# A change to a kernel

A Trainium2 kernel in raw Bass. Each change is traced through the code before it is run; then its result is given, and at the end why.

## The inputs

From the reference program:

~~~python
kernel_name = 'mk_macaron_d2_jaxref_r8_a1fea6'
~~~

The reference program's inputs, by name, type and shape:

~~~text
L0_attn_x: float32 [2, 1024, 128]
L0_attn_Wq: float32 [128, 128]
L0_attn_bq: float32 [128]
L0_attn_Wk: float32 [128, 128]
L0_attn_bk: float32 [128]
L0_attn_Wv: float32 [128, 1024]
L0_attn_bv: float32 [1024]
L0_attn_gamma: float32 [128]
L0_attn_beta: float32 [128]
L0_ffn_W_r: float32 [128, 128]
L0_ffn_W_k: float32 [128, 128]
L0_ffn_W_v: float32 [128, 128]
L0_ffn_mu_r: float32 [128]
L0_ffn_mu_k: float32 [128]
L1_attn_Wq: float32 [128, 128]
L1_attn_Wk: float32 [128, 128]
L1_attn_Wv: float32 [128, 128]
L1_attn_Wbeta: float32 [8, 128]
L1_attn_bbeta: float32 [8]
L1_attn_Walpha: float32 [8, 128]
L1_attn_balpha: float32 [8]
L1_attn_Wo: float32 [128, 128]
L1_attn_bo: float32 [128]
L1_ffn_Wr: float32 [128, 16]
L1_ffn_br: float32 [16]
L1_ffn_W1: float32 [16, 128, 128]
L1_ffn_b1: float32 [16, 128]
L1_ffn_g1: float32 [16, 128]
L1_ffn_be1: float32 [16, 128]
L1_ffn_W2: float32 [16, 128, 128]
L1_ffn_b2: float32 [16, 128]
~~~

## The kernel

This version passes the check below. Parts that the changes do not touch are left out, as marked.

~~~python
from contextlib import ExitStack
import concourse.bass as bass
from concourse import mybir
F32 = mybir.dt.float32
BF16 = mybir.dt.bfloat16
I32 = mybir.dt.int32
ACT = mybir.ActivationFunctionType
ALU = mybir.AluOpType
AX = mybir.AxisListType
P = 128
B, S = 2, 1024
NT = B * S // P
TB = NT // B
NH, DK = 8, 16
NE = 16
# ... lines 16 to 19 left out
PAD = 8
WCOLS = {}
_at = 0
for _name, _n in (("ffn_r", P), ("ffn_k", P), ("ffn_v", P), ("att_q", P), ("att_k", P),
                  ("lin_qkvab", 3 * P + 2 * NH), ("lin_o", P), ("router", NE), ("mu_r", 1), ("mu_k", 1),
                  ("gamma", 1), ("beta", 1), ("bq", 1), ("bk", 1), ("g1", NE), ("be1", NE)):
    WCOLS[_name] = (_at, _n)
    _at += _n
# ... lines 28 to 34 stand in the diff
RCOLS = {}
_at = 0
for _name, _n in (("bv", NH * P), ("bo", P), ("ab", 2 * NH), ("br", NE)):
# ... lines 38 to 40 left out
def build(nc, A):
    with ExitStack() as ctx:
        def sb(name, shape, dt=F32):
            return ctx.enter_context(nc.sbuf_tensor(name, shape, dt))
        def sem(name):
            return ctx.enter_context(nc.semaphore(name))
        x = sb("x", [P, NT, P])
        xl = sb("xl", [P, NT, P])
        xt = sb("xt", [P, B, PAD + S])
# ... lines 50 to 52 left out
        w1 = sb("w1", [P, NE, P])
        w2 = sb("w2", [P, NE, P])
        wvs = sb("wvs", [P, P])
# ... lines 56 to 66 stand in the diff
        onesb = sb("onesb", [P, P], BF16)
        route = sb("route", [P, 1712])
        identb = sb("identb", [P, P], BF16)
# ... lines 70 to 72 left out
        smalli = sb("smalli", [P, 2, 64], I32)
        nhalf = sb("nhalf", [P, TB])
        arena = sb("arena", [P, 32128])
# ... lines 76 to 82 stand in the diff
        zerof = zerob[:, :].bitcast(F32)
# ... lines 84 to 86 left out
        def cc(name):
            a, n = CCOLS[name]
            return cst[:, a:a + n]
# ... lines 90 to 102 left out
        def route_f(at, *shape):
            n = 1
            for d in shape:
                n *= d
            v = route[:, at:at + n]
            names = "abcd"[:len(shape)]
            if len(shape) == 1:
                return v
            return v.rearrange("p (" + " ".join(names) + ") -> p " + " ".join(names),
                               **{k: d for k, d in zip(names, shape)})
        def arena_b(at, *shape):
            n = 1
            for d in shape:
                n *= d
            v = arena[:, at:at + n // 2].bitcast(BF16)
            names = "abcd"[:len(shape)]
            return v.rearrange("p (" + " ".join(names) + ") -> p " + " ".join(names),
                               **{k: d for k, d in zip(names, shape)})
        s_x = [sem(f"x_loaded{half}") for half in range(B)]
        s_w = sem("weights_loaded")
        s_mix = sem("expert_weights_loaded")
        s_out = sem("out_stored")
# ... lines 125 to 132 stand in the diff
        s_get, s_ge = sem("g1_be1_turned"), sem("g1_be1_in")
# ... lines 134 to 136 left out
        class Steps:
            def __init__(self, eng, s):
                self.eng, self.s, self.n = eng, s, 0
            def mark(self, ins):
                ins.then_inc(self.s, 1)
                self.n += 1
                return self.n
            def step(self, ins):
                self.eng.wait_ge(self.s, self.mark(ins))
            def advance(self, chain):
                if chain.last:
                    self.eng.wait_ge(self.s, chain.last)
                chain.last = next(chain.steps, None)
                return chain.last is None
            def finish(self, chain):
                while not self.advance(chain):
                    pass
# ... lines 154 to 158 left out
        class Chain:
            def __init__(self, steps):
                self.steps, self.last = steps, 0
# ... lines 162 to 164 left out
        def bc(ap, shape):
            return ap.to_broadcast(shape)
# ... lines 167 to 175 left out
        class Raw:
            tp, xt = sem("raw_turned"), sem("raw_in")
# ... lines 178 to 180 left out
        def rsqrt(vs, out, v, n, at=12, ti=0):
# ... lines 182 to 190 left out
        STATS_DONE, VARIANCE_DONE, ROOT_DONE = 20, 7, 8
        def norm_pool_root(pool, n, half):
            k = ROOTS.index((n, half))
            pool.wait_ge(Norm.var, k + 1)
            r = rstd[:, TB * half:TB * (half + 1)]
            nc.gpsimd.tensor_tensor(r, small[:, 6, 0:TB], nhalf[:, :], ALU.pow).then_inc(Norm.root, 1)
        def norm_vector_stats(dve, vs, n, half, double, apply=True):
            lo, hi = TB * half, TB * (half + 1)
            for t in range(lo, hi):
                ins = nc.vector.bn_stats(stat[:, t, :], x[:, t, :])
                if t % 2 and t < hi - 1:
                    yield 0
            yield vs.mark(ins)
            me, mo = stat[:, lo:hi, 1], stat[:, lo:hi, 4]
            ve, vo = stat[:, lo:hi, 2], stat[:, lo:hi, 5]
            d, d2, v, v2 = (small[:, i, 0:TB] for i in (4, 5, 6, 7))
            scale, eps = (1.0 + EPS, EPS * EPS / (1.0 + EPS)) if double else (1.0, EPS)
            nc.vector.tensor_tensor(d, me, mo, ALU.subtract)
            nc.vector.scalar_tensor_tensor(out=v2, in0=ve, scalar=P * eps, in1=vo, op0=ALU.add, op1=ALU.add)
            yield vs.mark(nc.vector.tensor_tensor(mean[:, lo:hi], me, mo, ALU.add))
            nc.vector.tensor_scalar(mean[:, lo:hi], mean[:, lo:hi], 0.5, None, ALU.mult)
            yield vs.mark(nc.vector.scalar_tensor_tensor(out=d2, in0=d, scalar=0.25 * scale, in1=d, op0=ALU.mult, op1=ALU.mult))
            r = rstd[:, lo:hi]
            made = nc.vector.scalar_tensor_tensor(out=v, in0=v2, scalar=scale / P, in1=d2, op0=ALU.mult, op1=ALU.add)
            if (n, half) in ROOTS:
                made.then_inc(Norm.var, 1)
                for _ in range(n.lag):
                    yield 0
                dve.wait_ge(Norm.root, ROOTS.index((n, half)) + 1)
            else:
                yield vs.mark(made)
                yield from rsqrt(vs, r, v, TB)
            nc.vector.scalar_tensor_tensor(out=nmr[:, lo:hi], in0=mean[:, lo:hi], scalar=-1.0, in1=r,
                                           op0=ALU.mult, op1=ALU.mult).then_inc(n.stat, 1)
            if not apply:
                return
            for t in range(lo, hi, 2):
                ins = nc.vector.tensor_scalar(xl[:, t, :], x[:, t, :], mean[:, t:t + 1], rstd[:, t:t + 1],
                                              ALU.subtract, ALU.mult)
                if t < hi - 2:
                    yield 0
            ins.then_inc(n.xl_v, 1)
# ... lines 233 to 359 left out
        def ffn_vector_add(dve, vs, f, half, quads=(0, 1)):
# ... lines 361 to 371 left out
        NQ = 4
# ... lines 373 to 457 left out
        def att_tensor_qk(pe, half, i, groups=(0, 1)):
            if half:
                pe.wait_ge(n1.xt_a, n1.turned[1] + 1)
                pe.wait_ge(n1.xt_v, n1.turned[1] + 1)
# ... lines 462 to 484 left out
            return h, 3, K_PARTS, 512 * (what - 1), a_ks[0:96, 0, h, 512 * (what - 1):512 * what]
# ... lines 486 to 492 stand in the diff
            else:
# ... lines 494 to 510 left out
        def att_scalar_part1(act, i):
            act.wait_ge(a.raw, i + 1)
            nc.scalar.activation(two_banks(part_of(0, 3 * i)), ps[:, 2 * i:2 * i + 2, :], ACT.Identity,
                                 bias=att_bias(i)).then_inc(a.p1, 1)
        def att_scalar_f32(act, i):
            act.wait_ge(a.raw, 3 + i)
            nc.scalar.activation(two_banks(a_f1[i]), ps[:, 0:2, :], ACT.Identity, bias=att_bias(i)).then_inc(a.f32, 1)
# ... lines 518 to 549 left out
        def att_sync_back(sp, b, i, quad, first=0):
# ... lines 551 to 699 left out
        def att_vector(dve, vs, between, in_last_octet, copied):
# ... lines 701 to 736 left out
            def out_added(o):
                b, h0, half = octet(o)
                xq = x[:, TB * b + h0:TB * b + h0 + NQ, 64 * half:64 * (half + 1)]
# ... lines 740 to 773 left out
        def att_pool_negmax(pool, gs, octets):
            for o in octets:
# ... lines 776 to 787 left out
                nc.gpsimd.tensor_tensor(parts[:, 2, :], r1, parts[:, 1, :], ALU.subtract).then_inc(a.nm, 1)
# ... lines 789 to 793 left out
        def att_sync_ones(sp, b):
            sp.dma_start(a_ks[96:99, b, :, :].rearrange("p h s -> p (h s)").rearrange("p (a c) -> p a c", c=P),
                         bc(onesb[0:3, :].unsqueeze(1), [3, NH * S // P, P])).then_inc(a.stack[2 * b], 16)
        NTL = 2 * S // P + NE - 1
        NGR = (NTL + 3) // 4
        LEAD = 3
# ... lines 800 to 802 left out
        r_oh = [route_f(256, 2, TB, NE), route_f(512, 2, TB, NE)]
# ... lines 804 to 807 left out
        r_base = route_f(1064, 1 + NE)
# ... lines 809 to 813 left out
        r_e = [route_f(1388 + 32 * b, 4, TB) for b in range(B)]
        r_slot = [route_f(1452 + 16 * b, 2 * TB).bitcast(I32) for b in range(B)]
        r_tab = [route_f(1484 + 32 * b, 32).bitcast(I32) for b in range(B)]
# ... lines 817 to 826 stand in the diff
        t_xt = arena_f(14336, 2, 512)
# ... lines 828 to 831 left out
        TURN_IN_BANKS = (0, 1)
        HIDDEN_BANKS = (2, 3, 4, 5)
        TURN_BANK, OUT_BANK = 6, 7
        FILL_BANK = 2
        class Moe:
            logits, gap, gate = sem("e_logits"), sem("e_logit_gap"), sem("e_gate")
# ... lines 838 to 864 stand in the diff
                pe.wait_ge(Raw.xt, 2 * m.i + 1 + g)
# ... lines 866 to 868 left out
                if 3 in js:
# ... lines 870 to 876 stand in the diff
        def moe_tensor_turn_bases(pe, m):
# ... lines 878 to 880 left out
            pe.transpose(ps[0:NE, bank, 3 * P:4 * P], r_base[:, 1:1 + NE], cc("ident")).then_inc(m.turned, 1)
        def moe_tensor_scales(pe, m):
            bank = m.count_bank
            pe.wait_ge(m.pick, m.i + 1)
# ... lines 885 to 889 left out
        def moe_vector_gap(dve, vs, m):
# ... lines 891 to 898 left out
            rank = bc(cc("rank").unsqueeze(1), full)
# ... lines 900 to 910 left out
            nc.vector.tensor_tensor(d, m1, m2, ALU.subtract).then_inc(m.gap, 1)
            nc.vector.tensor_tensor(r_ohb.rearrange("p (e t) -> p t e", e=NE), r_oh[b][:, 0], r_oh[b][:, 1],
                                    ALU.add).then_inc(m.hot, 1)
        def moe_vector_slots(dve, vs, m):
# ... lines 915 to 937 left out
            yield vs.mark(nc.vector.tensor_tensor(r_end[0:1], bc(cc("tiles")[0:1].unsqueeze(2), full),
                                                  bc(r_base[0:1, 1:1 + NE].unsqueeze(1), full), ALU.is_ge))
# ... lines 940 to 948 stand in the diff
            nc.vector.scalar_tensor_tensor(out=r_hot[0:NE, 0, :], in0=cc("tiles")[0:NE],
                                           scalar=ps[0:NE, bank, 2 * P:2 * P + 1], in1=r_hot[0:NE, 1, :],
                                           op0=ALU.is_ge, op1=ALU.subtract).then_inc(m.pick, 1)
# ... lines 952 to 954 left out
            nc.vector.tensor_scalar(m2, d, -0.25, 0.25, ALU.mult, ALU.add).then_inc(m.gate, 1)
# ... lines 956 to 964 left out
        def moe_pool_send(pool, m, ahead_of={}):
# ... lines 966 to 970 left out
            for k in range(2):
                for j in range(TB):
                    if k * TB + j in ahead_of:
                        ahead_of[k * TB + j]()
# ... lines 975 to 990 stand in the diff
                pool.wait_ge(t.ys[k], 16 * 2 * (i + 1))
            for q in range(4):
                if i:
                    pool.wait_ge(t.yg[q], 64 * i)
                for j in (2 * q, 2 * q + 1):
                    for k in range(2):
                        if 2 * j + k in ahead_of:
                            ahead_of[2 * j + k]()
                        pool.indirect_dma_start(
                            out=t_yg[:, b, k, j, :], out_offset=None, in_=rows_out[b],
                            in_offset=bass.IndirectOffsetOnAxis(ap=r_slot[b][:, k * TB + j:k * TB + j + 1], axis=0))\
                            .then_inc(t.yg[q], 16)
        def moe_sync_load(sp, m, g):
            b, u = m.b, NGR * m.i + g
# ... lines 1005 to 1018 stand in the diff
            k = tiles_in(g)
            act.dma_start(rows_out[b].rearrange("(j p) c -> p j c", p=P)[:, 4 * g:4 * g + k, :],
                          t_y[:, u % 4, 0:k, :]).then_inc(t.ys[u % 4], 16)
# ... lines 1022 to 1029 stand in the diff
            last = u0 + 2 * NGR
            where = {}
            def turn_in(u):
                m, g = pair[(u - u0) // NGR], (u - u0) % NGR
                pe.wait_ge(t.xg[g], 16 * (m.i + 1))
                if u >= u0 + 2:
# ... lines 1036 to 1042 stand in the diff
                if g == 0:
                    pe.wait_ge(m.tab, m.i + 1)
                regs = [pe.alloc_register(f"e{u}_{j}") for j in range(4)]
                pe.load(regs, r_tab[m.b][0:1, 4 * g:4 * g + 4])
                at = [pe.snap(r, min_val=0, max_val=(NE - 1) * P) for r in regs]
                where[u] = regs, at
                pe.wait_ge(t.xtc, u + 1)
                if u >= u0 + 4:
                    pe.wait_ge(t.z, u - 3)
                bank = HIDDEN_BANKS[u % 4]
# ... lines 1053 to 1059 stand in the diff
                    pe.wait_ge(t.ac, u if u < last - 1 else u - 1)
# ... lines 1061 to 1067 stand in the diff
                pe.wait_ge(t.ac, u + 1)
                bank = out_bank(last - u)
                if u == last - 1:
                    pe.wait_ge(t.yc, u - 1)
# ... lines 1072 to 1086 stand in the diff
            pe.wait_ge(pair[0].slot, pair[0].i + 1)
# ... lines 1088 to 1122 stand in the diff
            return TURN_IN_BANKS[1] if left == 2 else OUT_BANK
        def moe_scalar(act, pair, between):
            u0 = NGR * pair[0].i
# ... lines 1126 to 1141 stand in the diff
                                               bias=r_sel[m.b][:, 1, k:k + 1], scale=r_sel[m.b][:, 0, k:k + 1])
# ... lines 1143 to 1168 stand in the diff
            store(last - 4)
# ... lines 1170 to 1176 left out
            store(last - 1)
# ... lines 1178 to 1184 stand in the diff
                ins.then_inc(t.ss, 1)
# ... lines 1186 to 1197 left out
            def scaled(u):
# ... lines 1199 to 1205 stand in the diff
            last = u0 + 2 * NGR - 1
            for u in range(u0 - 1, last + 1, 2):
# ... lines 1208 to 1210 left out
                dve.wait_ge(t.ss, groups[-1] + 1)
# ... lines 1212 to 1218 left out
        def moe_vector_add(dve, vs, m, quarters=range(4)):
            b = m.b
            dve.wait_ge(m.gate, m.i + 1)
            for q in quarters:
                dve.wait_ge(t.yg[q], 64 * (m.i + 1))
                for j in (2 * q, 2 * q + 1):
                    xq = x[:, TB * b + j, :]
# ... lines 1226 to 1228 left out
                for j in (2 * q, 2 * q + 1):
                    xq = x[:, TB * b + j, :]
# ... lines 1231 to 1256 left out
        FRONT_STEPS = {step: (kind, i) for kind, steps in FRONT.items() for i, step in enumerate(steps)}
        KAB = P + NG
        KAB_TILES = ((0, 1, 2), (3, 4, 5), (6, 7))
        FRONT_BANKS = [(4, 5, 6, 7), (6, 7)]
        class l:
            tables = sem("l_rope_tables")
            sums, centred, swapped = sem("l_weight_sums"), sem("l_weights_centred"), sem("l_weights_swapped")
            tp, xt = sem("l_x_turned"), sem("l_x_in")
            gate = sem("l_gates")
            sig, bet, ln = sem("l_sigmoids"), sem("l_beta"), sem("l_ln_beta")
            cum, dec, dqs, dqr = sem("l_sums"), sem("l_decays"), sem("l_query_decay"), sem("l_query_decay_spread")
            kp, kr, kd = sem("l_k_gate_products"), sem("l_k_times_table"), sem("l_k_roped")
# ... lines 1269 to 1279 left out
        def front_in(b, step):
            kind, i = FRONT_STEPS[step]
# ... lines 1282 to 1309 left out
        class LinTensor:
# ... lines 1311 to 1323 left out
            def turn(self, g):
                bank = self.bank("turn", g)
                self.pe.wait_ge(self.m.added, 4 * self.m.i + 2 * g + 2)
                for j in range(4):
                    ins = self.pe.transpose(ps[:, bank, j * P:(j + 1) * P], x[:, TB * self.b + 4 * g + j, :], cc("ident"))
                ins.then_inc(l.tp, 1)
# ... lines 1330 to 1398 left out
                ins.then_inc(l.o, 1)
# ... lines 1400 to 1406 stand in the diff
                                         start=False, stop=(j == 3))
# ... lines 1408 to 1577 left out
                vs.step(nc.vector.tensor_tensor(l_tot[b], l_tot[b], bc(cc("head").unsqueeze(1), [P, TB, NH]), ALU.mult))
# ... lines 1579 to 1632 left out
        def lin_vector(dve, vs, m, n, after, m5):
# ... lines 1634 to 1648 left out
            norms = Chain(norm_vector_stats(dve, vs, n, 1, False, False))
# ... lines 1650 to 1674 left out
            norms = Chain(norm_vector_stats(dve, vs, after, 0, False))
# ... lines 1676 to 1692 left out
            norms = Chain(norm_vector_stats(dve, vs, after, 1, False))
# ... lines 1694 to 1711 left out
        n4 = Norm((8, 9))
        n5 = Norm((10, 11), (8, 9))
        ROOTS = [(n0, 0), (n0, 1), (n1, 0), (n1, 1), (n2, 0), (n3, 0), (n2, 1), (n4, 0), (n4, 1), (n5, 0), (n5, 1)]
        m3 = [Moe(b, b, n3, ((4, 1), (6, 7))[b]) for b in range(B)]
        m5 = [Moe(2 + b, b, n5, (6, 7)) for b in range(B)]
        block = ctx.enter_context(nc.Block())
        @block.sync
        def _(sp):
            for g in range(4):
                sp.dma_start(x[:, 4 * g:4 * g + 4, :],
                             A["x"].rearrange("(t p) d -> p t d", p=P)[:, 4 * g:4 * g + 4, :]).then_inc(s_x[g // 2], 16)
            sp.dma_start(w[:, :], A["wpack"]).then_inc(s_w, 16)
            sp.dma_start(cst[:, :], A["consts"][:, 0:CTOTAL]).then_inc(s_w, 16)
# ... lines 1725 to 1733 stand in the diff
            att_sync_back(sp, 0, 0, 0, 512)
# ... lines 1735 to 1744 left out
            sp.wait_ge(s_set, 2)
            for b in range(B):
                sp.dma_start(rows_in[b].rearrange("(p j) c -> p (j c)", p=P)[:, 0:15 * 256].rearrange("p (a b) -> p a b", b=256),
                             bc(zerof[:, :].unsqueeze(1), [P, 15, 256])).then_inc(s_clean, 16)
# ... lines 1749 to 1753 left out
            sp.dma_start(w1[:, :, :], A["w1"].rearrange("e c f -> c e f")).then_inc(s_mix, 16)
# ... lines 1755 to 1762 stand in the diff
                sp.dma_start(l_rope[:, k, :], A["consts"][:, CTOTAL + 2 * S * k:CTOTAL + 2 * S * (k + 1)]).then_inc(l.tables, 16)
            moe_sync(sp, m3)
            sp.dma_start(l_vp.rearrange("p t h d -> p (t h d)").rearrange("p (a b) -> p a b", b=256),
                         bc(zerof[:, :].unsqueeze(1), [P, 16, 256])).then_inc(l.clear, 16)
            moe_sync(sp, m5)
            out_view = A["out"].rearrange("(t p) d -> p t d", p=P)
            for q in range(8):
                sp.wait_ge(Moe.added, 4 * B + q + 1)
                sp.dma_start(out_view[:, 2 * q:2 * q + 2, :], x[:, 2 * q:2 * q + 2, :]).then_inc(s_out, 16)
            sp.wait_ge(s_out, 128)
        def out_bias_parts(steps):
# ... lines 1774 to 1779 left out
            steps.step(nc.gpsimd.memset(bo3[:, :], 0.0))
            steps.step(nc.gpsimd.tensor_copy(bo3[0:1], parts[0][0:1]))
# ... lines 1782 to 1796 stand in the diff
                                accum_op=ALU.add).then_inc(s_b1row, 16)
        @block.gpsimd
        def _(pool):
            nc.gpsimd.memset(xt[:, :, 0:PAD], 0.0).then_inc(s_set, 1)
            nc.gpsimd.memset(zerob[:, :], 0.0).then_inc(s_set, 1)
            nc.gpsimd.memset(nhalf[:, :], -0.5).then_inc(s_nhalf, 1)
            att_pool_set(pool)
            nc.gpsimd.memset(a_sel[:, :, :], 0.0).then_inc(a.onesv, 1)
# ... lines 1805 to 1811 stand in the diff
            nc.gpsimd.memset(r_run[:, 0:8], 0.0).then_inc(s_set, 1)
            nc.gpsimd.memset(r_base[:, 0:1], 0.0).then_inc(s_set, 1)
            norm_pool_root(pool, n0, 1)
            pool.wait_ge(a.onesv, 3)
# ... lines 1816 to 1829 stand in the diff
            att_pool_negmax(pool, steps, range(6, 7))
            add_bias(pool)
            att_pool_negmax(pool, steps, range(7, NO))
            norm_pool_root(pool, n3, 0)
            norm_pool_root(pool, n2, 1)
# ... lines 1835 to 1841 stand in the diff
            moe_pool_send(pool, m5[1])
            moe_pool_fetch(pool, m5[0])
# ... lines 1844 to 1888 left out
        def vector_between(vs):
            stats = Chain(norm_vector_stats(nc.vector, vs, n2, 0, False))
            first = out_at[3] + 1
            def between(dve, u):
                if u == 3:
                    norm_vector_xt(dve, n1, 1, permuted=True, affine=True)
                if u == 16:
                    att_vector_values(dve, 1)
                if u in (38, 42):
                    att_vector_rest(dve, 1, (u - 38) // 4)
                if u in (46, 50):
                    att_vector_part3(dve, 1, (u - 46) // 4)
                if first <= u:
                    vs.advance(stats)
                if u == len(ring) - 1:
                    vs.finish(stats)
# ... lines 1905 to 1913 left out
        def centre_experts(dve, vs):
# ... lines 1915 to 1918 left out
            nc.vector.tensor_tensor(w1[:, :, :], w1[:, :, :], bc(mw.unsqueeze(2), [P, NE, P]), ALU.subtract).then_inc(s_w1, 1)
        @block.vector
        def _(dve):
            vs = Steps(dve, s_v)
            dve.wait_ge(s_x[0], 32)
            vs.finish(Chain(norm_vector_stats(dve, vs, n0, 0, False)))
            dve.wait_ge(s_x[1], 32)
# ... lines 1926 to 1932 stand in the diff
            ffn_vector_mix(dve, vs, n0, f0, 0)
# ... lines 1934 to 1936 left out
            nc.vector.tensor_reduce(wvs[:, :], arena_f(28672, P, 8), AX.X, ALU.add).then_inc(s_wvs, 1)
# ... lines 1938 to 1948 left out
            norms = Chain(norm_vector_stats(dve, vs, n1, 1, True))
# ... lines 1950 to 1959 left out
            att_vector_values(dve, 0)
# ... lines 1961 to 1967 stand in the diff
            dve.wait_ge(a.stored[3], 48)
            norms = Chain(norm_vector_stats(dve, vs, n2, 1, False))
# ... lines 1970 to 1977 left out
            norms = Chain(norm_vector_stats(dve, vs, n3, 1, False))
# ... lines 1979 to 1984 left out
            vs.finish(norms)
            slots = Chain(moe_vector_slots(dve, vs, m3[1]))
# ... lines 1987 to 1997 stand in the diff
        @block.scalar
        def _(act):
# ... lines 2000 to 2048 left out
        @block.tensor
        def _(pe):
# ... lines 2051 to 2057 stand in the diff
            ffn_tensor_k(pe, f0, 0)
# ... lines 2059 to 2093 left out
            def between_m3(k):
                if k == 0:
                    moe_tensor_turn_bases(pe, m3[1])
# ... lines 2097 to 2102 stand in the diff
                pe.wait_ge(l.dqtc, 2 * B - 1 + g)
# ... lines 2104 to 2114 left out
            def routed_before(g):
                pe.wait_ge(l.y, 3 + g)
                pe.wait_ge(m5[0].pick if g else m5[0].gsel, m5[0].i + 1)
# ... lines 2118 to 2129 left out
            def between_m5(k):
                if k == 0:
                    moe_tensor_turn_bases(pe, m5[1])
# ... lines 2133 to 2138 stand in the diff
        a, n = CCOLS[name]
        c[:, a:a + n] = v
# ... lines 2141 to 2152 left out
    put("rank", NE - np.arange(NE)[None, :])
    put("quarter", (i[:, None] // DK) % 4 == np.arange(4)[None, :])
# ... lines 2155 to 2162 stand in the diff
    import concourse.bacc as _bacc
# ... lines 2164 to 2172 left out
    rows = _np.concatenate([rowv(g["L0_attn_bv"]), rowv(g["L1_attn_bo"]), rowv(g["L1_attn_balpha"]),
# ... lines 2174 to 2179 left out
    A = {k: nc.dram_tensor(f"in_{k}", v.shape, F32, kind="ExternalInput").ap() for k, v in arrays.items()}
    A["out"] = nc.dram_tensor("out_x", (B * S, P), F32, kind="ExternalOutput").ap()
# ... lines 2182 to 2184 left out
~~~

## The check

Each version is built for the chip and then run in the instruction-level simulator with its race detector on. The run must end, and the outputs must be finite and agree with the reference within bounds. A version can fail by a data race, a semaphore race, a deadlock, NaN or inf, wrong values, a read of memory that it has not written, or a refusal by the build. The simulator fills memory that was never written with NaN and refuses most reads of bytes that still belong to an earlier tile. The race detector takes semaphore waits and drains, with what follows from them, as order. Queue order serves between TensorE's matmuls and transposes, except in the row-tile case below; on another engine it does not order a compute instruction's write after an earlier compute instruction's read, whatever the distance. It also counts as data races, when nothing orders them, two engines on one PSUM bank and 32-partition quadrant, reads included; two matmuls from different row tiles of one tiling mode into one bank and quadrant; and two Pool instructions in which different Q7 cores both read or both write the same 16 partitions, the cores being counted from each operand's start partition. A wait on an engine's compute instruction covers its earlier compute instructions. Most reads of SBUF or PSUM bytes last written under another tensor's name are refused, padding included.

## Change 1, to the kernel above

~~~diff
--- before.py
+++ after.py
@@ -28,7 +28,7 @@
 WTOTAL = _at
 CCOLS = {}
 _at = 0
-for _name, _n in (("ident", P), ("causal", P), ("blocks", P), ("rank", NE), ("quarter", 4), ("ones", P), ("head", NH), ("tiles", 32), ("tile", 1), ("pick", 8)):
+for _name, _n in (("ident", P), ("causal", P), ("blocks", P), ("rank", NE), ("quarter", 4), ("ones", P), ("head", NH), ("tiles", 32)):
     CCOLS[_name] = (_at, _n)
     _at += _n
 CTOTAL = _at
@@ -56,11 +56,7 @@
         bvs = sb("bvs", [P, P + 2 * NH])
         b1 = sb("b1", [NE, P])
         b1r = sb("b1r", [NE, P])
-        b2 = sb("b2", [NE, P])
-        b2r = sb("b2r", [NE, P])
-        b2p = sb("b2p", [NE, 3, P], BF16)
-        brow = sb("brow", [24, B, 4, P], BF16)
-        pick = sb("pick", [24, 8, P], BF16)
+        b2d = sb("b2d", [P, TB, P])
         bo3 = sb("bo3", [96, P], BF16)
         ge = sb("ge", [NE, 2, P])
         laterb = sb("laterb", [P, P], BF16)
@@ -76,7 +72,6 @@
         ps = ctx.enter_context(nc.psum_tensor("ps", [P, 8, 512], F32))
         scratch = nc.dram_tensor("att_parts", [B, 2, NH, 3, DK, S], BF16, kind="Internal").ap()
         n_rows = (2 * S // P + NE - 1) * P
-        bias_parts = nc.dram_tensor("bias_parts", [NE, 3, P], BF16, kind="Internal").ap()
         b1_rows = nc.dram_tensor("b1_rows", [NE, P], F32, kind="Internal").ap()
         rows_in = [nc.dram_tensor(f"rows_in{b}", [n_rows, P], F32, kind="Internal").ap() for b in range(B)]
         rows_out = [nc.dram_tensor(f"rows_out{b}", [n_rows, P], F32, kind="Internal").ap() for b in range(B)]
@@ -125,8 +120,8 @@
         s_v = sem("vector_steps")
         s_p = sem("pool_steps")
         s_set = sem("constants_set")
-        s_b2row = sem("b2_rows_stored")
-        s_w10, s_bias = sem("w1_first_rows_loaded"), sem("bias_rows_ready")
+        s_b2z, s_b2d = sem("b2_places_cleared"), sem("b2_places_loaded")
+        s_w10, s_bias = sem("w1_first_rows_loaded"), sem("b1_rows_ready")
         s_b1st, s_b1row = sem("b1_rows_stored"), sem("b1_rows_spread")
         s_w1 = sem("experts_centred")
         s_clean = sem("rows_cleared")
@@ -486,7 +481,7 @@
         def att_tensor_select(pe, i):
             h, first, parts, at, _ = select_of(i)
             if i == 0:
-                pe.wait_ge(s_set, 9)
+                pe.wait_ge(s_set, 8)
             if i < 2:
                 pe.wait_ge(a.r1, 2)
                 pe.wait_ge(a.p3, i + 1)
@@ -817,10 +812,7 @@
         r_sel = [route_f(1548 + 64 * b, 2, 32) for b in range(B)]
         r_slotf = route_f(1676, 2 * TB)
         r_end = arena_f(19520, 32, NE)
-        r_bias = arena_b(20032, 3, P)
-        r_tix = [route_f(1692 + b, 1).bitcast(I32) for b in range(B)]
-        r_te = route_f(1694, NE)
-        r_tc = route_f(1710, 1)
+        r_gt = route_f(0, B, P)
         t_xg = arena_f(0, B, NGR, 4, P)
         t_y = arena_f(8192, 4, 4, P)
         t_yg = arena_f(10240, B, 2, TB, P)
@@ -838,27 +830,40 @@
             hot, count = sem("e_one_hot"), sem("e_counts")
             base, slot, tab = sem("e_bases"), sem("e_slots"), sem("e_tile_table")
             turned, pick = sem("e_bases_turned"), sem("e_tile_one_hot")
-            tix = sem("e_tile_experts")
-            got, rows_got = [sem(f"e_bias_rows{b}") for b in range(B)], [sem(f"e_bias_rows_in{b}") for b in range(B)]
+            gw, gwt, gwc, gb = sem("e_gate_rows"), sem("e_gate_rows_turned"), sem("e_gate_rows_in"), sem("e_b2_by_gates")
             gs, gsel = sem("e_scales_summed"), sem("e_scales_in")
             rows_sent = [sem(f"e_rows_sent{b}") for b in range(B)]
             added = sem("e_x_added")
             def __init__(self, i, b, n, banks):
                 self.i, self.b, self.n = i, b, n
                 self.logit_bank, self.count_bank = banks
-                self.sent, self.bias, self.brow = self.rows_sent[b], self.got[b], self.rows_got[b]
-                self.turn = i // B + 1
+                self.sent = self.rows_sent[b]
                 self.all_sent = 16 * 2 * TB * (i // B + 1)
         class t:
             xg = [sem(f"t_rows_loaded{g}") for g in range(NGR)]
-            xt, xtc = sem("t_rows_turned"), sem("t_rows_in")
-            h, ss = sem("t_hidden"), sem("t_hidden_stats")
-            z, zt, ac = sem("t_normed"), sem("t_normed_turned"), sem("t_gelu")
-            y, yc = sem("t_out"), sem("t_out_copied")
+            made = sem("t_products_of_a_round")
+            xtc, ss = sem("t_rows_in"), sem("t_hidden_stats")
+            z, ac, yc = sem("t_normed"), sem("t_gelu"), sem("t_out_copied")
             ys = [sem(f"t_out_stored{k}") for k in range(4)]
             yg = [sem(f"t_out_gathered{k}") for k in range(4)]
         def tiles_in(g):
             return min(4, NTL - 4 * (g % NGR))
+        ROUNDS = 2 * NGR + 8
+        def in_round(u, lag):
+            c = u % (2 * NGR) + lag
+            return ROUNDS * (u // (2 * NGR)) + max(c + LEAD + 2, 1)
+        def in_tail(u, i):
+            return ROUNDS * (u // (2 * NGR)) + 2 * NGR + 1 + i
+        def turned_in(u):
+            return in_round(u, -LEAD - 2)
+        def hidden_made(u):
+            return in_round(u, -LEAD)
+        def turned(u):
+            left = 2 * NGR - u % (2 * NGR)
+            return in_tail(u, {3: 2, 2: 3, 1: 5}[left]) if left <= 3 else in_round(u, 0)
+        def out_made(u):
+            left = 2 * NGR - u % (2 * NGR)
+            return in_tail(u, {4: 1, 3: 4, 2: 6, 1: 7}[left]) if left <= 4 else in_round(u, 1)
         def moe_tensor_logits(pe, m, groups=(0, 1), js=(0, 1, 2, 3)):
             b = m.b
             for g in groups:
@@ -870,7 +875,7 @@
                     ins.then_inc(m.logits, 1)
         def moe_tensor_count(pe, m):
             bank = m.count_bank
-            pe.wait_ge(s_set, 6)
+            pe.wait_ge(s_set, 5)
             pe.wait_ge(m.hot, m.i + 1)
             pe.matmul(ps[:, bank, 0:P], laterb[:, :], r_ohb[:, :], start=True, stop=True)
             pe.matmul(ps[:, bank, P:2 * P], onesb[:, :], r_ohb[:, :], start=True, stop=True).then_inc(m.count, 1)
@@ -940,9 +945,6 @@
             yield vs.mark(nc.vector.tensor_reduce(r_cnt[0:1], r_end[0:1], AX.X, ALU.add))
             yield vs.mark(nc.vector.tensor_scalar(r_cnt[0:1], r_cnt[0:1], NE - 1.0, None, ALU.min))
             nc.vector.tensor_scalar(r_tab[b][0:1], r_cnt[0:1], float(P), None, ALU.mult).then_inc(m.tab, 1)
-            yield vs.mark(nc.vector.tensor_scalar(r_te[0:32], r_base[0:32, 1:1 + NE], cc("tile")[0:32], None, ALU.is_le))
-            yield vs.mark(nc.vector.tensor_reduce(r_tc[0:32], r_te[0:32], AX.X, ALU.add))
-            nc.vector.tensor_scalar(r_tix[b][0:32], r_tc[0:32], NE - 1.0, None, ALU.min).then_inc(m.tix, 1)
             dve.wait_ge(m.turned, m.i + 1)
             yield vs.mark(nc.vector.tensor_scalar(r_hot[0:NE, 1, :], cc("tiles")[0:NE], ps[0:NE, bank, 3 * P:3 * P + 1], None,
                                                   ALU.is_ge))
@@ -975,16 +977,6 @@
                     pool.indirect_dma_start(
                         out=rows_in[b], out_offset=bass.IndirectOffsetOnAxis(ap=r_slot[b][:, k * TB + j:k * TB + j + 1], axis=0),
                         in_=xl[:, TB * b + j, :], in_offset=None).then_inc(m.sent, 16)
-                if k == m.b:
-                    moe_pool_bias(pool, m)
-        def moe_pool_bias(pool, m):
-            pool.wait_ge(m.tix, m.i + 1)
-            pool.wait_ge(s_b2row, 16)
-            if m.i:
-                pool.wait_ge(Moe.rows_got[1 - m.b], 48 * ((m.i - 1) // B + 1))
-            pool.indirect_dma_start(out=r_bias[0:32].rearrange("p i f -> p (i f)"), out_offset=None,
-                                    in_=bias_parts.rearrange("e i f -> e (i f)"),
-                                    in_offset=bass.IndirectOffsetOnAxis(ap=r_tix[m.b][0:32], axis=0)).then_inc(m.bias, 16)
         def moe_pool_fetch(pool, m, ahead_of={}):
             b, i = m.b, m.i
             for k in range(4):
@@ -1005,14 +997,10 @@
             if g == 0:
                 sp.wait_ge(m.sent, m.all_sent)
             if u >= NGR:
-                sp.wait_ge(t.xt, u - NGR + 1)
+                sp.wait_ge(t.made, turned_in(u - NGR))
             k = tiles_in(g)
             sp.dma_start(t_xg[:, b, g, 0:k, :],
                          rows_in[b].rearrange("(j p) c -> p j c", p=P)[:, 4 * g:4 * g + k, :]).then_inc(t.xg[g], 16)
-        def moe_sync_bias(sp, m):
-            sp.wait_ge(m.bias, 16 * m.turn)
-            for i in range(3):
-                sp.dma_start(brow[8 * i:8 * i + 8, m.b, :, :], r_bias[0:32, i, :]).then_inc(m.brow, 16)
         def moe_scalar_store(act, m, g):
             b, u = m.b, NGR * m.i + g
             act.wait_ge(t.yc, u + 1)
@@ -1022,8 +1010,6 @@
         def moe_sync(sp, pair):
             for m in pair:
                 for g in range(NGR):
-                    if g == (0, 4)[m.b]:
-                        moe_sync_bias(sp, m)
                     moe_sync_load(sp, m, g)
         def moe_tensor(pe, pair, between):
             u0 = NGR * pair[0].i
@@ -1036,7 +1022,7 @@
                     pe.wait_ge(t.xtc, u - 1)
                 for j in range(tiles_in(g)):
                     ins = pe.transpose(ps[:, TURN_IN_BANKS[u % 2], j * P:(j + 1) * P], t_xg[:, m.b, g, j, :], cc("ident"))
-                ins.then_inc(t.xt, 1)
+                return ins
             def hidden(u):
                 m, g = pair[(u - u0) // NGR], (u - u0) % NGR
                 k = tiles_in(g)
@@ -1053,7 +1039,7 @@
                 for j in range(k):
                     ins = pe.matmul(ps[:, bank, j * P:(j + 1) * P], t_xt[:, u % 2, j * P:(j + 1) * P],
                                     w1[:, :, :].rearrange("c e f -> c (e f)")[:, bass.ds(at[j], P)], start=True, stop=True)
-                ins.then_inc(t.h, 1)
+                return ins
             def turn(u):
                 g = (u - u0) % NGR
                 if u > u0 and u != last - 2:
@@ -1061,7 +1047,7 @@
                 pe.wait_ge(t.z, u + 1)
                 for j in range(tiles_in(g)):
                     ins = pe.transpose(ps[:, turn_bank(last - u), j * P:(j + 1) * P], t_z[:, u % 4, j, :], cc("ident"))
-                ins.then_inc(t.zt, 1)
+                return ins
             def out(u):
                 m, g = pair[(u - u0) // NGR], (u - u0) % NGR
                 k = tiles_in(g)
@@ -1072,15 +1058,12 @@
                 elif u >= u0 + 1 and u != last - 2:
                     pe.wait_ge(t.yc, u)
                 regs, at = where.pop(u)
-                if g == 0:
-                    pe.wait_ge(m.brow, 48 * m.turn)
-                pe.matmul(ps[:, bank, :], pick[:, g, :], brow[:, m.b, :, :], start=True, stop=False)
                 for j in range(k):
                     ins = pe.matmul(ps[:, bank, j * P:(j + 1) * P], t_a[:, u % 2, j * P:(j + 1) * P],
-                                    w2[:, :, :].rearrange("c e f -> c (e f)")[:, bass.ds(at[j], P)], start=False, stop=(j == k - 1))
-                ins.then_inc(t.y, 1)
+                                    w2[:, :, :].rearrange("c e f -> c (e f)")[:, bass.ds(at[j], P)], start=True, stop=True)
                 for r in regs:
                     pe.free_register(r)
+                return ins
             def counts_read(m):
                 pe.wait_ge(m.pick, m.i + 1)
                 pe.wait_ge(m.gsel, m.i + 1)
@@ -1088,35 +1071,60 @@
             counts_read(pair[0])
             pe.wait_ge(s_w1, 1)
             turn_in(u0)
+            turn_in(u0 + 1).then_inc(t.made, 1)
             keep_clock(pe, HIDDEN_BANKS[3], 2)
-            hidden(u0)
-            turn_in(u0 + 1)
-            between(0)
-            turn_in(u0 + 2)
-            hidden(u0 + 1)
-            turn_in(u0 + 3)
-            hidden(u0 + 2)
+            for k in range(LEAD):
+                hidden(u0 + k)
+                turn_in(u0 + k + 2).then_inc(t.made, 1)
+                if k == 0:
+                    between(0)
             between(1)
             keep_clock(pe, HIDDEN_BANKS[3], 6)
             pe.wait_ge(pair[1].slot, pair[1].i + 1)
             for u in range(u0, last - LEAD):
                 hidden(u + LEAD)
-                if u + LEAD + 1 < last and u + LEAD + 1 != u0 + NGR:
-                    turn_in(u + LEAD + 1)
-                turn(u)
+                if u + LEAD + 2 < last:
+                    turn_in(u + LEAD + 2)
+                ins = turn(u)
                 if u == u0:
                     counts_read(pair[1])
                 else:
-                    out(u - 1)
-                if u + LEAD + 1 == u0 + NGR:
-                    turn_in(u + LEAD + 1)
-            out(last - LEAD - 1)
-            turn(last - 3)
-            turn(last - 2)
-            out(last - 3)
-            turn(last - 1)
-            out(last - 2)
-            out(last - 1)
+                    ins = out(u - 1)
+                ins.then_inc(t.made, 1)
+            out(last - 4).then_inc(t.made, 1)
+            turn(last - 3).then_inc(t.made, 1)
+            turn(last - 2).then_inc(t.made, 1)
+            out(last - 3).then_inc(t.made, 1)
+            turn(last - 1).then_inc(t.made, 1)
+            out(last - 2).then_inc(t.made, 1)
+            out(last - 1).then_inc(t.made, 1)
+        def moe_tensor_b2(pe, pair):
+            pe.wait_ge(Moe.gw, pair[1].i + 1)
+            pe.wait_ge(s_b2d, 16 * TB)
+            for m in pair:
+                ins = pe.transpose(ps[:, TURN_IN_BANKS[0], m.b * P:(m.b + 1) * P], r_oh[m.b][:, 0].rearrange("p t e -> p (t e)"), cc("ident"))
+            ins.then_inc(Moe.gwt, 1)
+            pe.wait_ge(Moe.gwc, pair[1].i // B + 1)
+            for m in pair:
+                for q in range(2):
+                    ins = pe.matmul(ps[:, HIDDEN_BANKS[2 * m.b + q], :], r_gt[:, m.b, :], b2d[:, 4 * q:4 * q + 4, :], start=True, stop=True)
+                ins.then_inc(Moe.gb, 1)
+        def moe_vector_b2(dve, vs, pair):
+            for m in pair:
+                dve.wait_ge(m.gate, m.i + 1)
+                for k in range(2):
+                    ins = nc.vector.tensor_tensor(r_oh[m.b][:, k], r_oh[m.b][:, k], bc(r_e[m.b][:, k, :].unsqueeze(2), [P, TB, NE]), ALU.mult)
+                vs.step(ins)
+                nc.vector.tensor_tensor(r_oh[m.b][:, 0], r_oh[m.b][:, 0], r_oh[m.b][:, 1], ALU.add).then_inc(Moe.gw, 1)
+            turn = pair[1].i // B + 1
+            dve.wait_ge(Moe.gwt, turn)
+            nc.vector.tensor_copy(r_gt[:, :, :], ps[:, TURN_IN_BANKS[0], 0:B * P].rearrange("p (b t) -> p b t", b=B)).then_inc(Moe.gwc, 1)
+        def moe_vector_b2_add(dve, vs, m):
+            dve.wait_ge(Moe.gb, m.i + 1)
+            for q in (2 * m.b, 2 * m.b + 1):
+                xq = x[:, 4 * q:4 * q + 4, :]
+                ins = nc.vector.tensor_tensor(xq, xq, ps[:, HIDDEN_BANKS[q], :].rearrange("p (a b) -> p a b", a=4), ALU.add)
+            vs.step(ins)
         def turn_bank(left):
             return TURN_IN_BANKS[0] if left == 2 else TURN_BANK
         def out_bank(left):
@@ -1126,16 +1134,12 @@
             last = u0 + 2 * NGR
             def rows(u):
                 k = tiles_in(u)
-                act.wait_ge(t.xt, u + 1)
-                if u >= u0 + 2:
-                    act.wait_ge(t.h, u - 1)
+                act.wait_ge(t.made, turned_in(u))
                 nc.scalar.activation(t_xt[:, u % 2, 0:P * k], ps[:, TURN_IN_BANKS[u % 2], 0:P * k], ACT.Identity,
                                      bias=cc("ident")[:, 0:1]).then_inc(t.xtc, 1)
             def gelu(u):
                 m, g = pair[(u - u0) // NGR], (u - u0) % NGR
-                act.wait_ge(t.zt, u + 1)
-                if u >= u0 + 2:
-                    act.wait_ge(t.y, u - 1)
+                act.wait_ge(t.made, turned(u))
                 for j in range(tiles_in(g)):
                     k = 4 * g + j
                     ins = nc.scalar.activation(t_a[:, u % 2, j * P:(j + 1) * P], ps[:, turn_bank(last - u), j * P:(j + 1) * P], ACT.Gelu,
@@ -1143,26 +1147,24 @@
                 ins.then_inc(t.ac, 1)
             def out_in(u):
                 k = tiles_in(u)
-                act.wait_ge(t.y, u + 1)
+                act.wait_ge(t.made, out_made(u))
                 if u >= 4:
                     act.wait_ge(t.ys[u % 4], 16 * (u // 4))
                 nc.scalar.activation(t_y[:, u % 4, 0:k, :], ps[:, out_bank(last - u), 0:P * k].rearrange("p (j f) -> p j f", f=P), ACT.Copy)\
                     .then_inc(t.yc, 1)
-            for u in range(u0, u0 + LEAD + 1):
+            for u in range(u0, u0 + LEAD + 2):
                 rows(u)
             between()
             def store(u):
                 moe_scalar_store(act, pair[(u - u0) // NGR], (u - u0) % NGR)
             for u in range(u0, last - LEAD):
-                if u >= u0 + 2:
-                    store(u - 2)
-                if u + LEAD + 1 < last and u + LEAD + 1 != u0 + NGR:
-                    rows(u + LEAD + 1)
                 gelu(u)
                 if u > u0:
                     out_in(u - 1)
-                if u + LEAD + 1 == u0 + NGR:
-                    rows(u + LEAD + 1)
+                if u + LEAD + 2 < last:
+                    rows(u + LEAD + 2)
+                if u > u0 and u < last - 4:
+                    store(u - 1)
             out_in(last - 4)
             store(last - 5)
             gelu(last - 3)
@@ -1178,7 +1180,7 @@
         def moe_vector_tiles(dve, vs, pair, slots, behind):
             u0 = NGR * pair[0].i
             def summed(u):
-                dve.wait_ge(t.h, u + 1)
+                dve.wait_ge(t.made, hidden_made(u))
                 at, pos = place(u)
                 for j in range(tiles_in(u)):
                     ins = nc.vector.bn_stats(t_ss[:, at, pos + j, :], ps[:, HIDDEN_BANKS[u % 4], j * P:(j + 1) * P])
@@ -1199,7 +1201,7 @@
                 k = tiles_in(u)
                 at, pos = place(u)
                 if u >= u0 + 4:
-                    dve.wait_ge(t.zt, u - 3)
+                    dve.wait_ge(t.made, turned(u - 4))
                 nc.vector.tensor_tensor(
                     t_z[:, u % 4, 0:k, :], ps[:, HIDDEN_BANKS[u % 4], 0:P * k].rearrange("p (j f) -> p j f", f=P),
                     bc(t_rs[:, at, pos:pos + k].unsqueeze(2), [P, k, P]), ALU.mult).then_inc(t.z, 1)
@@ -1400,7 +1402,7 @@
             def project(self, half):
                 g = 2 * self.b + half
                 self.pe.wait_ge(l.oc, g + 1)
-                self.pe.wait_ge(s_set, 10)
+                self.pe.wait_ge(s_set, 9)
                 self.pe.matmul(ps[:, 4 + g % 2, :], onesb[0:96, :], bc(bo3[:, :].unsqueeze(1), [96, 4, P]), start=True, stop=False)
                 for j in range(4):
                     ins = self.pe.matmul(ps[:, 4 + g % 2, j * P:(j + 1) * P], l_ot[self.b][:, 4 * half + j, :], wc("lin_o"),
@@ -1725,9 +1727,8 @@
             sp.dma_start(row[:, :], A["rows"].to_broadcast([P, RTOTAL])).then_inc(s_w, 16)
             sp.dma_start(arena_f(28672, NH * P), A["wv"]).then_inc(s_wv, 16)
             sp.dma_start(b1[:, :], A["b1"]).then_inc(s_mix, 16)
-            sp.dma_start(b2[:, :], A["b2"]).then_inc(s_mix, 16)
             sp.dma_start(b1r[:, :], A["w1"][:, 0, :]).then_inc(s_w10, 16)
-            sp.wait_ge(s_set, 5)
+            sp.wait_ge(s_set, 4)
             att_sync_ones(sp, 0)
             for i in range(2):
                 att_sync_store(sp, 0, i)
@@ -1755,8 +1756,9 @@
             sp.dma_start(w2[:, :, :], A["w2"].rearrange("e c f -> c e f")).then_inc(s_mix, 16)
             sp.wait_ge(s_bias, 1)
             sp.dma_start(b1_rows, b1[:, :]).then_inc(s_b1st, 16)
-            sp.wait_ge(s_bias, 2)
-            sp.dma_start(bias_parts, b2p[:, :, :]).then_inc(s_b2row, 16)
+            sp.wait_ge(s_b2z, 1)
+            for j in range(TB):
+                sp.dma_start(b2d[NE * j:NE * (j + 1), j, :], A["b2"]).then_inc(s_b2d, 16)
             att_sync_negmax_rows(sp, 5, NO)
             sp.wait_ge(n2.stat, n2.stats[1] + 1)
             for k in range(2):
@@ -1782,15 +1784,12 @@
             steps.step(nc.gpsimd.tensor_copy(bo3[32:33], parts[1][32:33]))
             nc.gpsimd.tensor_copy(bo3[64:65], parts[2][64:65]).then_inc(s_set, 1)
         def bias_rows(pool, steps):
-            pool.wait_ge(s_mix, 32)
+            pool.wait_ge(s_mix, 16)
             pool.wait_ge(s_w10, 16)
             nc.gpsimd.tensor_tensor(b1[:, :], b1[:, :], b1r[:, :], ALU.subtract).then_inc(s_bias, 1)
-            steps.step(nc.gpsimd.tensor_copy(b2p[:, 0, :], b2[:, :]))
-            steps.step(nc.gpsimd.tensor_tensor(b2r[:, :], b2[:, :], b2p[:, 0, :], ALU.subtract))
-            steps.step(nc.gpsimd.tensor_copy(b2p[:, 1, :], b2r[:, :]))
-            nc.gpsimd.tensor_tensor(b2p[:, 2, :], b2r[:, :], b2p[:, 1, :], ALU.subtract).then_inc(s_bias, 1)
+            nc.gpsimd.memset(b2d[:, :, :], 0.0).then_inc(s_b2z, 1)
         def add_bias(pool):
-            pool.wait_ge(s_mix, 64)
+            pool.wait_ge(s_mix, 48)
             pool.wait_ge(s_b1st, 16)
             nc.gpsimd.dma_start(w1[:, :, :].rearrange("c e f -> c (e f)"),
                                 b1_rows.rearrange("(a e) f -> a (e f)", a=1).to_broadcast([P, NE * P]),
@@ -1805,7 +1804,6 @@
             pool.wait_ge(s_nhalf, 1)
             norm_pool_root(pool, n0, 0)
             pool.wait_ge(s_w, 48)
-            nc.gpsimd.tensor_copy(pick[:, :, :], bc(cc("pick")[0:24].unsqueeze(2), [24, 8, P])).then_inc(s_set, 1)
             nc.gpsimd.tensor_copy(identb[:, :], cc("ident")).then_inc(s_set, 1)
             nc.gpsimd.tensor_copy(onesb[:, :], cc("ones")).then_inc(s_set, 1)
             nc.gpsimd.tensor_scalar(laterb[:, :], cc("causal"), -1.0, None, ALU.add).then_inc(s_set, 1)
@@ -1816,14 +1814,14 @@
             nc.gpsimd.tensor_copy(a_sel[:, :, 16:48].rearrange("p h (r d) -> p h r d", r=2),
                                   bc(cc("ident")[:, 0:4 * DK].rearrange("p (h d) -> p h d", h=4).unsqueeze(2), [P, 4, 2, DK]))\
                 .then_inc(s_set, 1)
-            pool.wait_ge(s_set, 9)
+            pool.wait_ge(s_set, 8)
             steps = Steps(pool, s_p)
             norm_pool_root(pool, n1, 0)
             norm_pool_root(pool, n1, 1)
             pool.wait_ge(a.v, 2)
             lin_pool_swap(pool)
             out_bias_parts(steps)
-            pool.wait_ge(s_set, 10)
+            pool.wait_ge(s_set, 9)
             bias_rows(pool, steps)
             att_pool_negmax(pool, steps, range(1, 6))
             norm_pool_root(pool, n2, 0)
@@ -1835,7 +1833,7 @@
             moe_pool_send(pool, m3[0])
             moe_pool_send(pool, m3[1])
             moe_pool_fetch(pool, m3[0])
-            moe_pool_fetch(pool, m3[1], {2: lambda: norm_pool_root(pool, n4, 0)})
+            moe_pool_fetch(pool, m3[1], {6: lambda: norm_pool_root(pool, n4, 0)})
             norm_pool_root(pool, n4, 1)
             norm_pool_root(pool, n5, 0)
             moe_pool_send(pool, m5[0], {13: lambda: norm_pool_root(pool, n5, 1)})
@@ -1926,7 +1924,7 @@
             norms = Chain(norm_vector_stats(dve, vs, n0, 1, False))
             for _ in range(7):
                 vs.advance(norms)
-            dve.wait_ge(s_set, 4)
+            dve.wait_ge(s_set, 3)
             dve.wait_ge(s_w, 48)
             norm_vector_xt(dve, n0, 0)
             vs.advance(norms)
@@ -1961,7 +1959,7 @@
             vs.finish(norms)
             slots = Chain(moe_vector_slots(dve, vs, m3[0]))
             def behind_last_values():
-                dve.wait_ge(s_set, 8)
+                dve.wait_ge(s_set, 7)
                 for _ in range(5):
                     vs.advance(slots)
             att_vector(dve, vs, vector_between(vs), vector_in_last_octet, behind_last_values)
@@ -1987,11 +1985,20 @@
             for _ in range(SLOT_DONE):
                 vs.advance(slots)
             def behind_m3():
+                moe_vector_b2(dve, vs, m3)
+                moe_vector_b2_add(dve, vs, m3[0])
                 moe_vector_add(dve, vs, m3[0])
-                vs.finish(Chain(norm_vector_stats(dve, vs, n4, 0, False, False)))
+                norms = Chain(norm_vector_stats(dve, vs, n4, 0, False, False))
+                for _ in range(VARIANCE_DONE):
+                    vs.advance(norms)
+                moe_vector_b2_add(dve, vs, m3[1])
+                vs.finish(norms)
             moe_vector_tiles(dve, vs, m3, slots, behind_m3)
             slots = lin_vector(dve, vs, m3, n4, n5, m5)
             def behind_m5():
+                moe_vector_b2(dve, vs, m5)
+                for m in m5:
+                    moe_vector_b2_add(dve, vs, m)
                 moe_vector_add(dve, vs, m5[0])
             moe_vector_tiles(dve, vs, m5, slots, behind_m5)
             moe_vector_add(dve, vs, m5[1])
@@ -2051,7 +2058,7 @@
             pe.wait_ge(s_set, 2)
             keep_clock(pe, 0, CLOCK_FILL)
             pe.wait_ge(s_w, 48)
-            pe.wait_ge(s_set, 4)
+            pe.wait_ge(s_set, 3)
             norm_tensor(pe, n0, 0)
             lin_tensor_sums(pe)
             keep_clock(pe, 0, 3)
@@ -2097,6 +2104,7 @@
                 else:
                     moe_tensor_scales(pe, m3[1])
             moe_tensor(pe, m3, between_m3)
+            moe_tensor_b2(pe, m3)
             pe.wait_ge(t.yc, 2 * NGR)
             def turned_before(g):
                 pe.wait_ge(l.y, 2)
@@ -2133,6 +2141,7 @@
                 else:
                     moe_tensor_scales(pe, m5[1])
             moe_tensor(pe, m5, between_m5)
+            moe_tensor_b2(pe, m5)
 def shape_constants(np):
     c = np.zeros((P, CTOTAL + 4 * S), np.float32)
     def put(name, v):
@@ -2155,8 +2164,6 @@
     put("ones", 1.0)
     put("head", i[:, None] // DK == np.arange(NH)[None, :])
     put("tiles", P * np.arange(32)[None, :])
-    put("tile", P * i[:, None])
-    put("pick", i[:, None] % 8 == np.arange(8)[None, :])
     return c
 def kernel(**inputs):
     import numpy as _np
~~~

### Trace

1. The hunks in order.
 - CCOLS loses `tile` and `pick`.
 - `b2`, `b2r`, `b2p`, `brow`, `pick` and DRAM `bias_parts` go. `b2d` [128, 8, 128] F32 arrives.
 - `s_b2row` becomes `s_b2z` and `s_b2d`.
 - `s_set` thresholds drop by one (9→8, 6→5, 10→9, 5→4, 4→3, 8→7), with the `pick` copy removed.
 - `r_bias`, `r_tix`, `r_te` and `r_tc` go. `r_gt = route_f(0, B, P)` arrives.
 - Moe gains `gw`, `gwt`, `gwc`, `gb`.
 - `t.xt`, `t.h`, `t.zt` and `t.y` become `t.made`, with round formulas.
 - The tile-expert vector steps, `moe_pool_bias` and `moe_sync_bias` go.
 - `out` loses its bias matmul; `turn_in` runs one group further ahead.
 - `moe_tensor_b2` uses banks 0 and 2–5. `moe_vector_b2` and `moe_vector_b2_add` are new.
 - ACT waits and stores are reordered.
 - `s_mix` thresholds change 32→16 and 64→48.
 - The Pool root for n4 moves from key 2 to key 6. `behind_m3`, `behind_m5` and the PE calls change.

2. Do the `t.made` counts fit? NTL = 16+15 = 31, so NGR = 8 and ROUNDS = 24. Increments: one after `turn_in(u0 + 1)`, three in the LEAD loop, 13 in the main loop, seven in the tail, total 24. Group 0: `turned_in` = 1, `hidden_made` = 2, `turned` = 5, `out_made` = 6. PE gives hidden(0) at 2, turn(0) at 5 and out(0) at u=1, value 6. Middle group 7: turn_in 7 (main u=2, 5+2), hidden 9 (u=4), turn 12, out 13. Tail: out(12)=18, turn(13)=19, turn(14)=20, out(13)=21, turn(15)=22, out(14)=23, out(15)=24. The formulas give the same values, and the second pair starts from 24.

3. Are the removed WAR waits replaced? `rows(u)` overwrites `t_xt[u%2]`, last read by hidden(u-2), whose value is c. `rows` waits for `turned_in(u)` = c, so that read is covered. `gelu(u)` needs out(u-2), value c+4, and waits for c+5. In the tail, gelu 13 waits 19 against 17, gelu 14 waits 20 against 18, and gelu 15 waits 22 against 21. MATMULs complete in program order according to the Trainium skill's TensorE page, so one mark covers the earlier ones.

4. Can the later marks deadlock? In round u, hidden(u+3) needs rows(u+3), available from value u+3. turn_in(u+5) needs `xtc` u+4, the same rows. turn(u) needs gelu(u-1), from value u+4. It also needs z(u), with hidden(u) at u+2; a pair partner u+1 is at u+3. All precede mark u+5. The body of the pair loop is left out, so a deeper look-ahead cannot be checked. At startup, mark 2 is issued before `between(0)`.

5. ACT stores: in the loop, u=1..11 stores 0..10; then `store(last-5)` = 11, and `store(last - 4)` follows. `ys` for slot reuse refers to u-4, stored earlier. No gap.

6. `s_set`: the removed copy was the third increment. Now identb=3, onesb=4, laterb=5, r_run=6, r_base=7, a_sel=8 and bo3=9. Each changed threshold matches. `s_mix`: b1, w1, w2 = 48, and b1 alone is first, at 16. Lines between b1 and w1 are partly left out; the kind of wait is as it was.

7. Is the b2 arithmetic right? Pool clears `b2d`, and SP waits `s_b2z` and issues eight DMAs, 128 in total. PE waits `16 * TB` = 128. Row (t,e) holds b2[e] only in tile t. The transposed gates r_gt [te, token] as stationary give the gate-weighted b2 per tile. Each output is 512 F32, one bank. `q in (2 * m.b, 2 * m.b + 1)` addresses x tiles 4q..4q+3 and the matching bank. `gw` reaches 2 and 4, `gwt`/`gwc` 1 and 2, `gb` i+1: all match. The in-place products are followed by `vs.step` before their sum.

8. Are the banks free when `moe_tensor_b2` starts? Bank 0 last held turn(14), read by gelu(14); out(15) waited for `t.ac` 16. Banks 2–5 were last read by the z products; turn(15) waited for `t.z` 16. The `yc` readers use banks 7 and 1. The transposes' DVE reader is covered by `gwc`. Entry is safe.

9. Are the banks free when they are next written? For m3 the results lie in 2,3 (b=0) and 4,5 (b=1). In `behind_m3`, DVE runs `moe_vector_b2_add(dve, vs, m3[0])`, then `moe_vector_add(dve, vs, m3[0])`, then seven norm steps, and only then `moe_vector_b2_add(dve, vs, m3[1])`, which reads banks 4 and 5. PE after `moe_tensor_b2` waits only `pe.wait_ge(t.yc, 2 * NGR)` in the printed lines, an ACT count. It then enters the linear layer, where `FRONT_BANKS = [(4, 5, 6, 7), (6, 7)]` gives batch 0 banks 4 and 5.

10. Does the linear layer's wait close it? `turn(g)` waits `self.m.added, 4 * self.m.i + 2 * g + 2`. For b=0, g=0 that is 2, and for g=1 it is 4. Both are reached inside `moe_vector_add(m3[0])`, before DVE reaches the m3[1] add. Nothing printed makes PE wait for that read: `gb` is raised by PE itself, and no semaphore is raised by `moe_vector_b2_add` that PE awaits. A transpose into bank 4 or 5 is thus unordered with the DVE read and may overwrite the sums. The first steps have no earlier front reader to wait for. The exact mapping in `self.bank` is left out, but four banks in rotation would meet 4 and 5 within the first steps. Before the change, banks 4 and 5 were free once `t.z` was complete, so the `yc` wait sufficed.

11. The m5 side: both b2 adds precede `moe_vector_add(m5[0])`, and no PE work is printed after. `behind_m3` at Pool key 6: the pool root needs the n4 variance, made before the b2 add; no cycle. `r_gt` at route 0..255 may share bytes with the logits, whose next use by DVE follows the `gb` wait.

12. Weighing: round counts, gates and thresholds hold. The fault met first is the reuse of banks 4 and 5 by the batch 0 front while DVE's m3[1] bias read is still outstanding. Its certainty depends on the left-out bank mapping. The forecast is a data race on a PSUM bank.

Verdict before the run: it fails with a data race (chance of passing: 38 in 100).

### Result

The version failed with a data race.

~~~text
PsumBankConflict: PSUM bank conflict (core 0): DVE READ(ps) and the earlier PE WRITE(ps) both use PSUM bank 4, partitions 0-31, and nothing orders them: the earlier instruction is PE instruction #1471 and engine DVE is only synchronized with PE instructions through #1455.
Prior Instruction I-7220 :  PE Matmult out=[dt.float32@ps_set+2192:[[4096, 128], [1, 144]]] in=[dt.float32@bvs_set:[[144, 128], [1, 144]], dt.float32@xt_set+904:[[2064, 128], [1, 128]]] start_tensor_calc=True stop_tensor_calc=True tile_size=(128, 128) tile_position=(0, 0)  update:S[l_k_gate_products]++1
Current Instruction I-2107 : DVE TensorTensor wait:S[e_b2_by_gates]>=2 out=[dt.float32@x_set+1024:[[2048, 128], [1, 512]]] in=[dt.float32@x_set+1024:[[2048, 128], [1, 512]], dt.float32@ps_set+2048:[[4096, 128], [1, 512]]] op=AluOpType.add 
~~~

## Trying a fix

Step 10 found this: the PE product raising `l_k_gate_products` writes bank 4, unordered with the DVE add waiting `e_b2_by_gates` >= 2. The repair can put that read before an awaited DVE signal; moving it ahead of `moe_vector_add(dve, vs, m3[0])` lets `m.added` carry the order.

~~~diff
--- before.py
+++ after.py
@@ -1988,9 +1988,9 @@
                 moe_vector_b2(dve, vs, m3)
                 moe_vector_b2_add(dve, vs, m3[0])
+                moe_vector_b2_add(dve, vs, m3[1])
                 moe_vector_add(dve, vs, m3[0])
                 norms = Chain(norm_vector_stats(dve, vs, n4, 0, False, False))
                 for _ in range(VARIANCE_DONE):
                     vs.advance(norms)
-                moe_vector_b2_add(dve, vs, m3[1])
                 vs.finish(norms)
             moe_vector_tiles(dve, vs, m3, slots, behind_m3)
~~~

Both bias adds now finish before the first `added` increment, so the wait of `turn(0)` for two increments covers the reads of banks 2 to 5. The `gb` wait for 2 needs no later DVE step, so no cycle is seen, and no count changes. The remaining risks are a left-out front write ahead of `turn(0)` and a second fault in the unreached linear or m5 part. Chance of passing: 83 in 100.

The patched version passed the check.

The run confirms that the earlier read orders the front's writes behind it and that no second fault shows, in the simulator; the patched version was not run on a chip. It cures the fault. It gives up placing the m3[1] add after n4's variance steps, whose `VARIANCE_DONE` loop now splits nothing. That DVE raises `added` inside `moe_vector_add`, and that the k-gate product comes behind `turn(0)`, rests on left-out lines; the pass agrees with both. The m5 side already had this order.

## Why change 1 failed

The deciding rule, that unordered engines may not share a bank and quadrant, is in the check and the Trainium skill's PSUM page. In the former kernel no DVE read of bias sums existed, and the hidden banks were finished through `t.z`. A chip is harmed: sums can be overwritten before the read, and overlapping accesses raise `PSUM_COLLISION` (not run).

The trace in hindsight. The forecast was right, and by the real cause. Steps 9 and 10 decided it. The recount holds: 1+3+13+7 = 24 marks, `s_set` up to 9, `s_mix` 48. Step 10 offered "A transpose into bank 4 or 5" as a possibility; the reported write is a k-gate product, a matmul, and the transposes' banks stay unprinted. Its "four banks in rotation" was a guess over left-out lines; the result settles that bank 4 is reached. The patched version's pass supports the counts and the m5 side, for the simulator only.

To carry over. When a change leaves results in PSUM past the end of a phase, list the banks that later work writes and check that its first write to each shared bank and quadrant is ordered after the last read there, for example by a wait on a semaphore that this read or a later compute instruction of its engine raises. Here a new reader stood behind the `added` marks that release the front, on banks that the front uses.
